# A change to a kernel

A Trainium2 kernel in raw Bass. Each change is traced through the code before it is run; then its result is given, and at the end why.

## The inputs

From the reference program:

~~~python
kernel_name = 'mk_adj_ffn_d1_adj_r2_26b363'
_drawn_inputs = setup_inputs
def setup_inputs(seed: int=0):
    np.random.seed(seed)
    _w = jnp.asarray
    def _rec_inputs():
        import jax
        import jax.numpy as jnp
        _gk = jax.random.key(seed)
        x = -0.0005207 + 1.001 * jax.random.normal(jax.random.fold_in(_gk, 1), (32, 256, 256), jnp.float32)
        _a = jax.random.bernoulli(jax.random.fold_in(_gk, 2), 0.015625, (32, 256, 256))
        adj = _a.astype(jnp.int32)
        return (x, adj)
    x, adj = _rec_inputs()
    def _L0_gnn_setup():
        import jax, jax.numpy as jnp
        import numpy as np
        NEG_INF = -1e+30
        NEG_SLOPE = 0.2
        key = jax.random.key(seed)
        k1, k2, k3, k4, k5 = jax.random.split(key, 5)
        B, N, D, H = (2, 1024, 256, 8)
        k = D // H
        return {'x': jax.random.normal(k1, (B, N, D), dtype=jnp.float32), 'A': jax.random.randint(k2, (B, N, N), 0, 2, dtype=jnp.int32), 'W_proj': jax.random.normal(k3, (D, D), dtype=jnp.float32) * (1.0 / np.sqrt(D)), 'W_att': jax.random.normal(k4, (H, 2 * k), dtype=jnp.float32) * (1.0 / np.sqrt(2 * k)), 'b_att': jax.random.normal(k5, (H,), dtype=jnp.float32) * 0.01}
    _L0_gnn_all = _L0_gnn_setup()
    _L0_gnn_in = {k: v for k, v in _L0_gnn_all.items() if k in ('W_proj', 'W_att', 'b_att')}
    del _L0_gnn_all
    def _L0_ffn_setup():
        import jax, jax.numpy as jnp
        import numpy as np
        B, C, IN_LEN, OUT_LEN, E, TOP_K, N_I = (1, 4096, 256, 256, 8, 2, 16)
        key = jax.random.key(seed)
        ks = jax.random.split(key, 8)
        w = lambda k, shape, sc=0.02: jax.random.normal(k, shape, dtype=jnp.float32) * sc
        return {'x': jax.random.normal(ks[0], (B, C, IN_LEN), dtype=jnp.float32), 'Ins_tk': jax.random.normal(ks[1], (B, N_I, OUT_LEN), dtype=jnp.float32), 'gate_w': w(ks[2], (IN_LEN, E)), 'expert_w': w(ks[3], (E, IN_LEN, OUT_LEN)), 'expert_b': jnp.zeros((E, OUT_LEN), dtype=jnp.float32), 'gamma_w': w(ks[4], (E, OUT_LEN)), 'beta_w': w(ks[5], (E, OUT_LEN, OUT_LEN)), 'rmod_w': w(ks[6], (OUT_LEN, E))}
    _L0_ffn_all = _L0_ffn_setup()
    _L0_ffn_in = {k: v for k, v in _L0_ffn_all.items() if k in ('Ins_tk', 'gate_w', 'expert_w', 'expert_b', 'gamma_w', 'beta_w', 'rmod_w')}
    del _L0_ffn_all
    return {'x': x, 'adj': adj, 'L0_gnn_W_proj': _L0_gnn_in['W_proj'], 'L0_gnn_W_att': _L0_gnn_in['W_att'], 'L0_gnn_b_att': _L0_gnn_in['b_att'], 'L0_ffn_Ins_tk': _L0_ffn_in['Ins_tk'], 'L0_ffn_gate_w': _L0_ffn_in['gate_w'], 'L0_ffn_expert_w': _L0_ffn_in['expert_w'], 'L0_ffn_expert_b': _L0_ffn_in['expert_b'], 'L0_ffn_gamma_w': _L0_ffn_in['gamma_w'], 'L0_ffn_beta_w': _L0_ffn_in['beta_w'], 'L0_ffn_rmod_w': _L0_ffn_in['rmod_w']}
def setup_inputs(seed=0):
    import zlib
    import numpy as np
    out = dict(_drawn_inputs(seed))
    spreads = {'L0_ffn_expert_b': (0.0, 0.8)}
    factors = {'L0_gnn_b_att': 22.269,
     'L0_ffn_Ins_tk': 2.781,
     'L0_ffn_gate_w': 3.451,
     'L0_ffn_expert_w': 8.0,
     'L0_ffn_gamma_w': 8.0,
     'L0_ffn_beta_w': 2.882,
     'L0_ffn_rmod_w': 6.505}
    for name, (base, spread) in spreads.items():
        noise = np.random.default_rng([zlib.crc32(name.encode()), seed]).standard_normal(out[name].shape)
        drawn = base * np.exp(spread * noise) if base else spread * noise
        out[name] = jnp.asarray(drawn.astype(out[name].dtype))
    for name, factor in factors.items():
        out[name] = (out[name] * factor).astype(out[name].dtype)
    return out
~~~

## The kernel

This version passes the check below. Parts that the changes do not touch are left out, as marked.

~~~python
from contextlib import ExitStack
import concourse.bass as bass
from concourse import mybir
F32 = mybir.dt.float32
F32R = mybir.dt.float32r
BF16 = mybir.dt.bfloat16
I32 = mybir.dt.int32
ALU = mybir.AluOpType
ACT = mybir.ActivationFunctionType
AX = mybir.AxisListType
P = 128
EPS = 1e-5
SLOPE = 0.2
MASKED = -1e30
SENTINEL = -3e38
BOUND = 30.0
AR = 2
RING = 8
PARTS = 3
LAG = 5
FILL = 4
def program(nc, x, adj, W_proj, W_att, b_att, ins_tk, gate_w, expert_w, expert_b, gamma_t, beta_w, rmod_w, out):
    G, N, D = x.shape
    H, two_k = W_att.shape
    KH = two_k // 2
    E = gate_w.shape[1]
    NI = ins_tk.shape[1]
    T = N // P
    K = D // P
    HA = 2 * H
    X1 = KH + 1
    assert T == 2 and K == 2 and H * KH == D and D == N and E == 8 and G % 2 == 0
    row_dram = nc.dram_tensor("row_dram", [2, H * N], F32, kind="Internal").ap()
    with ExitStack() as ctx:
        def sb(name, shape, dt=F32):
            return ctx.enter_context(nc.sbuf_tensor(name, shape, dt))
        def bank(name, n=1):
            return ctx.enter_context(nc.psum_tensor(name, [P, 512] if n == 1 else [P, n, 512], F32))
        def sem(name):
            return ctx.enter_context(nc.semaphore(name))
        x_all = sb("x_all", [P, G, T, D])
# ... lines 42 to 46 left out
        ident = sb("ident", [P, P])
# ... lines 48 to 60 left out
        Q = big[:, :, :, :].rearrange("p k e d -> p (k e d)").bitcast(BF16).rearrange("p (b u h i) -> p b u h i", b=2, u=T, h=H)
# ... lines 62 to 70 left out
        insm = sb("insm", [P, K])
        gam_all = sb("gam_all", [P, E])
        gam_col = sb("gam_col", [E, 1])
        rgam = sb("rgam", [P, E])
        expb = sb("expb", [E, D])
        eye = sb("eye", [P, E, E])
        insd = sb("insd", [P, K, E, 3, E])
        gamd = sb("gamd", [E, 3, E])
# ... lines 79 to 83 left out
        V = Vr[0:E, :]
        stats = sb("stats", [P, T, 6])
        mv = sb("mv", [P, T, 2])
        vare = sb("vare", [P, T])
        mhalf = sb("mhalf", [P, T])
        rstd = sb("rstd", [P, T])
# ... lines 90 to 148 left out
        bT, bX, bS = bank("bT"), bank("bX"), bank("bS")
        bR = bank("bR", 2)
        bE = [bank(f"bE{i}") for i in range(3)]
        pT, pA, pB, pC = bT, bX, bS, bR[:, 0]
        pE = [bR[:, 1], *bE]
        names = """id_zero id_one eye16 consts w_in att_in small_in exp_in beta_in watt_prod watt_sum wp_hi wp_lo
            insm_mm insm_sb mod_mm mod_sb diag gate_hi gate_lo exp_scaled exp_hi exp_lo bet_mm v_raw v_hi v_lo v_sel v_sb
            wsq_d wsq_mm bnd_max bnd_ok flag_d x_in adj_in"""
        fast_names = """a_stats a_mv a_var a_rstd a_xn a_xT a_hi a_lo a_xp a_ev a_src a_beta a_mb a_mT a_mneg a_rT a_row
            row_out abc_in b_q b_thr b_t b_rho b_xe b_p0 b_r b_p1 b_p2 b_sum b_S b_Sb
            r_mm r_t0 r_n r_e r_ds r_rd r_o r_z r_x1
            c_stats c_mv c_var c_rstd c_xn c_xT c_hi c_lo c_lT c_lTs c_lb c_lg c_m8 c_vals c_lgm c_rep c_sel c_ex c_sum
            c_rec c_es c_cmb c_ch c_cl c_c3 c_cT c_cTs
            d_mm d_dve d_act d_link d_pool f_fin f_out"""
        slow_names = """stats_d mv_d vare_d rstd_d xn_d xT_mm xTh_d xTl_d xp_mm xh_d asrc_d adst_d mask1 mask2
            bc_mm vmax_d top1 top2 t_d l_d prob_d pT_mm pT_d o_mm rrow_d att_d x1_d
            fstats_d fmv_d fvare_d frstd_d fxn_d fxT_mm fxTh_d fxTl_d lg_mm lg_d m8_d vals_d rep_d sel_d nmx_d ex_d
            rex_d cmb_d cT_mm cT_d v_mm base_d e_mm e_acc out_d"""
        s = {n: sem(n) for n in (names + " " + fast_names).split()}
        s.update(zip(slow_names.split(), (s[n] for n in fast_names.split())))
        assert len(slow_names.split()) <= len(fast_names.split())
        def held(eng, name, value, const=("id_one", 2)):
            if isinstance(value, int):
                eng.wait_ge(s[name], value)
            else:
                register = eng.to_reg(value)
                eng.wait_ge(s[const[0]], const[1])
                eng.wait_ge(s[name], register)
        def fast_path(eng):
            eng.wait_ge(s["flag_d"], 1)
            return eng.value_load(flag[0:1, 0:1], min_val=0, max_val=1)
        def iterations(eng, body, end=G):
            def graphs(it):
                return [it - i if 0 <= it - i < G else None for i in range(LAG + 1)]
            for it in range(LAG + 1):
                body(it % 2, *graphs(it))
            with eng.Fori(LAG + 1, end, 2) as it:
                body(0, *(it - i for i in range(LAG + 1)))
                body(1, *(it + 1 - i for i in range(LAG + 1)))
            for it in range(end, G + LAG):
                body(it % 2, *graphs(it))
        def following(a):
            return None if a is None or (isinstance(a, int) and a + 1 == G) else a + 1
        block = ctx.enter_context(nc.Block())
        @block.sync
        def _(sp):
            def load_x(g, slot):
                sp.dma_start(x_all[:, slot], x[g].rearrange("(p t) d -> p t d", t=T)).then_inc(s["x_in"], 16)
            def load_adj(g, slot):
                sp.dma_start(adj_ring[:, slot], adj[g].rearrange("(p t) n -> p t n", t=T)).then_inc(s["adj_in"], 16)
            sp.dma_start(Wp[:, :, 0:D], W_proj.rearrange("(k p) o -> p k o", p=P)).then_inc(s["w_in"], 16)
            sp.dma_start(Watt[:, :, :, :].rearrange("p h c k -> p (h c k)"),
                         W_att.rearrange("h k -> (h k)").partition_broadcast(P)).then_inc(s["att_in"], 16)
            sp.dma_start(batt[:, :], b_att.partition_broadcast(P)).then_inc(s["att_in"], 16)
            load_x(0, 0)
            load_adj(0, 0)
            load_x(1, 1)
            sp.dma_start(insr[:, :], ins_tk[0]).then_inc(s["small_in"], 16)
            sp.dma_start(gate[:, :, :], gate_w.rearrange("(k p) e -> p k e", p=P)).then_inc(s["small_in"], 16)
            sp.dma_start(rmod[:, :, :], rmod_w.rearrange("(k p) e -> p k e", p=P)).then_inc(s["small_in"], 16)
            sp.dma_start(gammaT[:, :, :], gamma_t.rearrange("(k p) e -> p k e", p=P)).then_inc(s["small_in"], 16)
            sp.dma_start(expb[:, :], expert_b).then_inc(s["small_in"], 16)
            for k in range(K):
                sp.dma_start(big[:, k], expert_w[:, k * P:(k + 1) * P].rearrange("e p d -> p e d")).then_inc(s["exp_in"], 16)
            for k in range(K):
                sp.dma_start(beta_sb[:, k], beta_w[:, k * P:(k + 1) * P].rearrange("e p d -> p e d")).then_inc(s["beta_in"], 16)
            def body(par, a, b, r, c, d, f):
                if a is not None and not (isinstance(a, int) and a + 2 >= G):
                    sp.wait_ge(s["x_in"], (a + 2) * 16)
                    load_x(a + 2, (a + 2) % RING)
                if a is not None and not (isinstance(a, int) and a + 1 == G):
                    sp.wait_ge(s["adj_in"], (a + 1) * 16)
                    if not isinstance(a, int) or a >= 1:
                        sp.wait_ge(s["a_mb"], a)
                    load_adj(a + 1, 1 - par)
                if a is not None:
                    sp.wait_ge(s["a_row"], a + 1)
                    sp.dma_start(row_dram[par].rearrange("(h i) -> h i", h=H), arow[:, :]).then_inc(s["row_out"], 16)
                    sp.wait_ge(s["row_out"], (a + 1) * 16)
                    sp.dma_start(abc[:, par], row_dram[par].partition_broadcast(P)).then_inc(s["abc_in"], 16)
                if f is not None:
                    sp.wait_ge(s["f_fin"], f + 1)
                    sp.dma_start(out[f].rearrange("(p t) d -> p t d", t=T), acc2[:, 1 - par]).then_inc(s["f_out"], 16)
            with sp.If(fast_path(sp) == 1):
                iterations(sp, body, G - 4)
                sp.wait_ge(s["f_out"], G * 16)
            with sp.Else():
                sp.sem_inc(s["out_d"], 16)
                sp.wait_ge(s["bet_mm"], 1)
                for first, last in ((1, AR), (AR, G)):
                    with sp.Fori(first, last) as g:
                        if first == AR:
                            sp.wait_ge(s["x_in"], g * 16)
                            load_x(g, g)
                        sp.wait_ge(s["w_in"], 16)
                        sp.wait_ge(s["adj_in"], g * 16)
                        if first == AR:
                            sp.wait_ge(s["mask1"], (g - AR + 1) * T)
                        load_adj(g, g % AR)
                with sp.Fori(0, G) as g:
                    sp.wait_ge(s["e_acc"], (g + 1) * T * E)
                    sp.dma_start(out[g].rearrange("(p t) d -> p t d", t=T), acc[:, :, :]).then_inc(s["out_d"], 16)
                sp.wait_ge(s["out_d"], (G + 1) * 16)
        @block.gpsimd
        def _(pool):
# ... lines 254 to 264 left out
            pool.affine_select(out=ident[:, :], in_=ident[:, :], compare_op=ALU.not_equal, fill=1.0, base=0,
                               pattern=[[-1, P]], channel_multiplier=1).then_inc(s["id_one"], 1)
            pool.affine_select(out=eye[:, :, :], in_=eye[:, :, :], compare_op=ALU.not_equal, fill=1.0, base=0,
                               pattern=[[1, E], [-1, E]], channel_multiplier=0).then_inc(s["id_one"], 1)
            pool.affine_select(out=rowsel[:, 0:1], in_=rowsel[:, 0:1], compare_op=ALU.is_gt, fill=0.0, base=2 * E,
                               pattern=[[0, 1]], channel_multiplier=-1).then_inc(s["id_one"], 1)
            pool.affine_select(out=rowsel[:, 1:2], in_=rowsel[:, 1:2], compare_op=ALU.is_ge, fill=0.0, base=-2 * E,
                               pattern=[[0, 1]], channel_multiplier=1).then_inc(s["id_one"], 1)
            pool.wait_ge(s["id_one"], 4)
            pool.tensor_copy(ident16[:, :], ident[:, :]).then_inc(s["eye16"], 1)
            def rsqrt(pre, g, m, v, o):
                held(pool, pre + "_mv", (g + 1) * T)
                pool.tensor_scalar(v[:, :], m[:, :, 1], EPS, 1.0, ALU.add, ALU.mult).then_inc(s[pre + "_var"], 1)
                pool.wait_ge(s[pre + "_var"], g + 1)
                pool.tensor_tensor(o[:, :], v[:, :], mhalf[:, :], ALU.pow).then_inc(s[pre + "_rstd"], 1)
            def expert_scaled():
                pool.wait_ge(s["exp_in"], 16 * K)
                pool.wait_ge(s["mod_sb"], 3)
                for half in range(2):
                    es = slice(half * E // 2, (half + 1) * E // 2)
                    pool.tensor_tensor(big[:, :, es, :], big[:, :, es, :],
                                       gam_all[:, es].unsqueeze(1).unsqueeze(3).broadcast_to([P, K, E // 2, D]), ALU.mult).then_inc(s["exp_scaled"], 1)
            def fold(t, g, q):
                y = ybuf[:, 2 * t:2 * t + 2]
                pool.wait_ge(s["d_act"], g * 4 + 3 + t)
                pool.tensor_tensor(y[:, 0], y[:, 0], y[:, 1], ALU.add).then_inc(s["d_pool"], 1)
                pool.wait_ge(s["d_pool"], g * 4 + 2 * t + 1)
                pool.tensor_tensor(yfold[:, q, t, :], y[:, 0, 0, :], y[:, 0, 1, :], ALU.add).then_inc(s["d_pool"], 1)
            def body(par, a, b, r, c, d, f):
                other = 1 - par
                xe_t = xe[:, :, :, :, :].rearrange("p t h c k -> p t (h c k)")
                def weighed():
                    pool.wait_ge(s["a_ev"], (b + 1) * T)
                    pool.wait_ge(s["a_beta"], b + 1)
                    if not (isinstance(b, int) and b == 0):
                        pool.wait_ge(s["b_p2"], b)
                    pool.tensor_tensor(xe[:, :, :, :, :].rearrange("p t h c k -> p (t h) c k"),
                                       xh1[:, other].rearrange("p t h k -> p (t h) k").unsqueeze(2).broadcast_to([P, T * H, 2, X1]),
                                       beta2[:, :, :, :].rearrange("p t h c -> p (t h) c").unsqueeze(3).broadcast_to([P, T * H, 2, X1]),
                                       ALU.mult).then_inc(s["b_xe"], 1)
                def quotient(t):
                    pool.wait_ge(s["r_rd"], r * T + t + 1)
                    pool.tensor_tensor(oo[:, t, :].rearrange("p (h k) -> p h k", h=H), nn[:, t, :, 0:KH],
                                       rden[:, t, :].unsqueeze(2).broadcast_to([P, H, KH]), ALU.mult).then_inc(s["r_o"], 1)
                if b is not None:
                    weighed()
                if c is not None:
                    rsqrt("c", c, mv2, vare2, rstd2)
                if f is not None:
                    fold(1, f, other)
                if r is not None:
                    quotient(0)
                if b is not None:
                    pool.wait_ge(s["b_p0"], b + 1)
                    pool.tensor_tensor(xe_t, xe_t, xp[:, other, :, 0, :], ALU.subtract).then_inc(s["b_r"], 1)
                    if not (isinstance(b, int) and b == 0):
                        pool.wait_ge(s["b_S"], b)
                    pool.tensor_tensor(xsum[:, :, :], xh1[:, other, 0, :, 0:KH], xh1[:, other, 1, :, 0:KH], ALU.add).then_inc(s["b_sum"], 1)
                if b is not None:
                    pool.wait_ge(s["b_p1"], b + 1)
                    pool.tensor_tensor(xp[:, other, :, 2, :], xe_t, xp[:, other, :, 1, :], ALU.subtract).then_inc(s["b_p2"], 1)
                if r is not None:
                    quotient(1)
                if d is not None:
                    fold(0, d, par)
                if following(a) is not None:
                    if a is not None:
                        pool.wait_ge(s["a_xn"], (a + 1) * T)
                    rsqrt("a", following(a), mv, vare, rstd)
            with pool.If(fast_path(pool) == 1):
                rsqrt("a", 0, mv, vare, rstd)
                expert_scaled()
                iterations(pool, body, G - 2)
            with pool.Else():
                expert_scaled()
                with pool.Fori(0, G) as g:
                    mv_done = pool.to_reg((g + 1) * T)
                    pool.wait_ge(s["id_zero"], 2)
                    pool.wait_ge(s["mv_d"], mv_done)
                    pool.tensor_scalar(vare[:, :], mv[:, :, 1], EPS, None, ALU.add).then_inc(s["vare_d"], 1)
                    pool.wait_ge(s["vare_d"], g + 1)
                    pool.tensor_tensor(rstd[:, :], vare[:, :], mhalf[:, :], ALU.pow).then_inc(s["rstd_d"], 1)
                with pool.Fori(0, G) as g:
                    mv_done = pool.to_reg((g + 1) * T)
                    pool.wait_ge(s["id_zero"], 2)
                    pool.wait_ge(s["fmv_d"], mv_done)
                    pool.tensor_scalar(vare[:, :], mv[:, :, 1], EPS, None, ALU.add).then_inc(s["fvare_d"], 1)
                    pool.wait_ge(s["fvare_d"], g + 1)
                    pool.tensor_tensor(rstd[:, :], vare[:, :], mhalf[:, :], ALU.pow).then_inc(s["frstd_d"], 1)
        @block.scalar
        def _(act):
            act.preload_act_table(ACT.Exp)
            def expert_upper():
                for half in range(2):
                    es = slice(half * E // 2, (half + 1) * E // 2)
                    act.wait_ge(s["exp_scaled"], half + 1)
                    for k in range(K):
                        ins = act.activation(Weh[:, k, es, :].rearrange("p e d -> p (e d)"),
                                             big[:, k, es, :].rearrange("p e d -> p (e d)"), ACT.Copy)
                    ins.then_inc(s["exp_hi"], 1)
            def body(par, a, b, r, c, d, f):
                other = 1 - par
                def scaled(k, y):
                    if d is None:
                        return
                    q, t = (k - 1) // T, (k - 1) % T
                    act.wait_ge(s["d_mm"], d * 9 + k + 1)
                    act.wait_ge(s["c_cmb"], d + 1)
                    if not (isinstance(d, int) and d == 0):
                        act.wait_ge(s["d_pool"], (d - 1) * 4 + 2 * (t + 1))
                    for i in range(2):
                        ins = act.activation(ybuf[:, y, i, :], bE[k % 3][:, i * D:(i + 1) * D], ACT.Copy,
                                             scale=cmb2[:, par, t, 2 * q + i:2 * q + i + 1])
                    ins.then_inc(s["d_act"], 1)
                def evacuate(t):
                    act.wait_ge(s["a_xp"], a * T + t + 1)
                    act.activation(xh1[:, par, t, :, 0:KH], bX[:, 0:D].rearrange("p (h k) -> p h k", h=H), ACT.Copy)
                    act.activation(ab[:, par, t, :], bX[:, D:D + HA], ACT.Copy).then_inc(s["a_ev"], 1)
                def part(i, ready):
                    act.wait_ge(s[ready], b + 1)
                    act.activation(xp[:, other, :, i, :], xe[:, :, :, :, :].rearrange("p t h c k -> p t (h c k)"),
                                   ACT.Copy).then_inc(s[f"b_p{i}"], 1)
# ... lines 387 to 473 left out
                        act.wait_ge(s["nmx_d"], g * T + t + 1)
                        act.activation(ex[:, t, :], lg[:, t, 0:E], ACT.Exp, bias=nmx[:, t:t + 1], accum_out=exs[:, t:t + 1]).then_inc(s["ex_d"], 1)
                    act.wait_ge(s["cT_mm"], g + 1)
                    act.activation(cT[:, :, :].rearrange("e t n -> e (t n)"), pB[0:E, 0:N], ACT.Copy).then_inc(s["cT_d"], 1)
        @block.vector
        def _(dve):
            dve.wait_ge(s["w_in"], 16)
            dve.wait_ge(s["att_in"], 32)
            n = 0
            for k in range(K):
                for c in range(2):
                    if n:
                        dve.wait_ge(s["watt_sum"], n)
                    dve.tensor_tensor(wprod[:, :, :], Wp[:, k, 0:D].rearrange("p (h k) -> p h k", h=H), Watt[:, :, c, :],
                                      ALU.mult).then_inc(s["watt_prod"], 1)
                    n += 1
                    dve.wait_ge(s["watt_prod"], n)
                    dve.tensor_reduce(Wp[:, k, D + c * H:D + (c + 1) * H], wprod[:, :, :], AX.X, ALU.add).then_inc(s["watt_sum"], 1)
            dve.wait_ge(s["watt_sum"], n)
            dve.tensor_tensor(wsq[:, :, :], Wp[:, :, D:D + HA], Wp[:, :, D:D + HA], ALU.mult).then_inc(s["wsq_d"], 1)
            dve.tensor_copy(Wph[:, :, :], Wp[:, :, :]).then_inc(s["wp_hi"], 1)
            dve.wait_ge(s["wp_hi"], 1)
# ... lines 496 to 502 left out
            dve.wait_ge(s["bnd_ok"], 2)
            dve.tensor_tensor(flag[:, :], bnd[:, 2:3], bnd[:, 3:4], ALU.mult).then_inc(s["flag_d"], 1)
            dve.wait_ge(s["small_in"], 16 * 5)
            dve.tensor_copy(gateh[:, :, :], gate[:, :, :]).then_inc(s["gate_hi"], 1)
            dve.wait_ge(s["gate_hi"], 1)
            dve.tensor_tensor(gatel[:, :, :], gate[:, :, :], gateh[:, :, :].bitcast(F32), ALU.subtract).then_inc(s["gate_lo"], 1)
            dve.wait_ge(s["insm_mm"], 1)
            dve.tensor_copy(insm[:, :], bS[:, 0:K]).then_inc(s["insm_sb"], 1)
            dve.wait_ge(s["mod_mm"], 1)
            dve.tensor_copy(gam_all[:, :], bS[:, 16:16 + E]).then_inc(s["mod_sb"], 1)
            dve.tensor_copy(rgam[:, :], bS[:, 32:32 + E]).then_inc(s["mod_sb"], 1)
            dve.tensor_copy(gam_col[:, :], bS[0:E, 48:49]).then_inc(s["mod_sb"], 1)
            dve.wait_ge(s["mod_sb"], 3)
            dve.wait_ge(s["id_one"], 4)
            for k in range(K):
                dve.tensor_scalar(insd[:, k], eye[:, :, :].unsqueeze(2).broadcast_to([P, E, 3, E]), insm[:, k:k + 1], None,
                                  ALU.mult).then_inc(s["diag"], 1)
            dve.tensor_scalar(gamd[:, :, :], ident[0:E, 0:E].unsqueeze(1).broadcast_to([E, 3, E]), gam_col[:, 0:1], None,
                              ALU.mult).then_inc(s["diag"], 1)
            def expert_lower(half):
                es = slice(half * E // 2, (half + 1) * E // 2)
                dve.wait_ge(s["exp_hi"], half + 1)
                dve.tensor_tensor(Wel[:, :, es, :], big[:, :, es, :], Weh[:, :, es, :].bitcast(F32), ALU.subtract).then_inc(s["exp_lo"], 1)
            def v_rows():
                dve.wait_ge(s["bet_mm"], 1)
                dve.tensor_copy(Vr[:, :], bE[0][0:3 * E, 0:D]).then_inc(s["v_raw"], 1)
                dve.wait_ge(s["v_raw"], 1)
                dve.tensor_copy(Vh[:, :], Vr[:, :]).then_inc(s["v_hi"], 1)
                dve.wait_ge(s["v_hi"], 1)
                dve.tensor_tensor(Vl[:, :], Vr[:, :], Vh[:, :].bitcast(F32), ALU.subtract).then_inc(s["v_lo"], 1)
                dve.wait_ge(s["v_lo"], 1)
                dve.tensor_scalar(Vl[:, :], Vl[:, :], rowsel[:, 1:2], None, ALU.mult).then_inc(s["v_sel"], 1)
                dve.wait_ge(s["v_sel"], 1)
                dve.scalar_tensor_tensor(V3[:, :], Vh[:, :].bitcast(F32), rowsel[:, 0:1], Vl[:, :], ALU.mult, ALU.add).then_inc(s["v_sb"], 1)
            def moments(t, g, ready, rows, st, pre):
                held(dve, ready, rows)
                dve.bn_stats(st[:, t, :], x_all[:, g % RING, t, :]).then_inc(s[pre + "_stats"], 1)
            def mean_variance(g, st, m, pre):
                held(dve, pre + "_stats", (g + 1) * T)
                for t in range(T):
                    dve.bn_aggr(m[:, t, :], st[:, t, :]).then_inc(s[pre + "_mv"], 1)
            def body(par, a, b, r, c, d, f):
                other = 1 - par
                def targets(pair):
                    if b is None:
                        return
                    dve.wait_ge(s["b_t"], b * 4 + pair + 1)
                    dve.wait_ge(s["b_thr"], b + 1)
                    dve.tensor_tensor(Q[:, other, :, 2 * pair:2 * pair + 2, :], tb[:, :, 2 * pair:2 * pair + 2, :],
                                      thr[:, :, :].unsqueeze(2).broadcast_to([P, T, 2, N]), ALU.is_le).then_inc(s["b_q"], 1)
                def expert(k, half, number, before):
                    if d is None:
                        return
                    q, t = (k - 1) // T, (k - 1) % T
                    if half == 0:
                        dve.wait_ge(s["d_mm"], d * 9 + k + 1)
                        dve.wait_ge(s["d_dve"], d * 5 + before)
                    else:
                        dve.wait_ge(s["d_link"], d * 4 + number - 1)
                    dve.scalar_tensor_tensor(acc2[:, par, t, :], bE[k % 3][:, half * D:(half + 1) * D],
                                             cmb2[:, par, t, 2 * q + half:2 * q + half + 1], acc2[:, par, t, :], ALU.mult,
                                             ALU.add).then_inc(s["d_dve" if half else "d_link"], 1)
                sums = bR[:, :, 0:H * X1].rearrange("p f (h c) -> p f h c", c=2 * X1)
                def scaled_sums(t):
                    if r is None:
                        return
                    dve.wait_ge(s["r_mm"], r * T + t + 1)
                    dve.wait_ge(s["b_rho"], r + 1)
                    dve.tensor_tensor(nt[:, t].rearrange("p (f h) k -> p f h k", f=2), sums[:, :, :, 0:X1],
                                      rho[:, par, t, :].rearrange("p (f h) -> p f h", f=2).unsqueeze(3).broadcast_to([P, 2, H // 2, X1]),
                                      ALU.mult).then_inc(s["r_t0"], 1)
                def row_sums(t):
                    if r is None:
                        return
                    dve.wait_ge(s["r_t0"], r * T + t + 1)
                    dve.tensor_tensor(nn[:, t].rearrange("p (f h) k -> p f h k", f=2), sums[:, :, :, X1:2 * X1],
                                      nt[:, t].rearrange("p (f h) k -> p f h k", f=2), ALU.subtract).then_inc(s["r_n"], 1)
                def empty_rows(t):
                    if r is None:
                        return
                    dve.wait_ge(s["r_n"], r * T + t + 1)
                    dve.tensor_scalar(emp[:, t, :], nn[:, t, 0, KH:X1], 0.0, None, ALU.is_equal).then_inc(s["r_e"], 1)
                def denominators(t):
                    if r is None:
                        return
                    dve.wait_ge(s["r_e"], r * T + t + 1)
                    dve.tensor_scalar(dsum[:, t, :], nn[:, t, :, KH], emp[:, t, :], None, ALU.add).then_inc(s["r_ds"], 1)
                def row_weights(t):
                    if r is None:
                        return
                    dve.wait_ge(s["r_ds"], r * T + t + 1)
                    dve.reciprocal(rden[:, t, :], dsum[:, t, :]).then_inc(s["r_rd"], 1)
                def with_mean(t):
                    if r is None:
                        return
                    dve.wait_ge(s["r_o"], r * T + t + 1)
                    dve.wait_ge(s["b_Sb"], r + 1)
                    dve.scalar_tensor_tensor(oo[:, t, :], sbc[:, par, :], emp[:, t, :], oo[:, t, :], ALU.mult, ALU.add).then_inc(s["r_z"], 1)
                def row_out(t):
                    if r is None:
                        return
                    dve.wait_ge(s["r_z"], r * T + t + 1)
                    dve.scalar_tensor_tensor(x_all[:, r % RING, t, :], oo[:, t, :], 0.0, x_all[:, r % RING, t, :], ALU.max,
                                             ALU.add).then_inc(s["r_x1"], 1)
                def normalise(t, g, to, m, rs, pre):
                    if g is None:
                        return
                    if t == 0:
                        dve.wait_ge(s[pre + "_rstd"], g + 1)
                    dve.tensor_scalar(to[:, t, :], x_all[:, g % RING, t, :], m[:, t, 0:1], rs[:, t:t + 1], ALU.subtract,
                                      ALU.mult).then_inc(s[pre + "_xn"], 1)
                def lower(g, hi, lo, pre):
                    dve.wait_ge(s[pre + "_hi"], g + 1)
                    dve.tensor_tensor(lo.rearrange("p k t n -> p (k t n)"), bT[:, :],
                                      hi.rearrange("p k t n -> p (k t n)").bitcast(F32), ALU.subtract).then_inc(s[pre + "_lo"], 1)
                def neighbour_mask():
                    dve.wait_ge(s["adj_in"], (a + 1) * 16)
                    for t in range(T):
                        ins = dve.tensor_scalar(mb[:, t], adj_ring[:, par, t, :].rearrange("p (q u) -> p u q", u=T), 0, None, ALU.is_gt)
                    ins.then_inc(s["a_mb"], 1)
                def source_terms():
                    dve.wait_ge(s["a_ev"], (a + 1) * T)
                    dve.tensor_tensor(asrc2[:, par], ab[:, par, :, 0:H], batt[:, :].unsqueeze(1).broadcast_to([P, T, H]),
                                      ALU.add).then_inc(s["a_src"], 1)
                def base():
                    dve.wait_ge(s["d_mm"], d * 9 + 1)
                    if not (isinstance(d, int) and d <= 1):
                        dve.wait_ge(s["f_out"], (d - 1) * 16)
                    dve.tensor_tensor(acc2[:, par], bE[0][:, :].rearrange("p (t d) -> p t d", t=T), x_all[:, d % RING],
                                      ALU.add).then_inc(s["d_dve"], 1)
                def router_logits():
                    if c is None:
                        return
                    dve.wait_ge(s["c_lb"], c + 1)
                    dve.tensor_tensor(lg[:, :, 0:E], bS[:, 0:T * E].rearrange("p (t e) -> p t e", t=T),
                                      rgam[:, :].unsqueeze(1).broadcast_to([P, T, E]), ALU.add).then_inc(s["c_lg"], 1)
                def best():
                    if c is None:
                        return
                    held(dve, "c_lg", c + 1)
                    for t in range(T):
                        dve.max(m8[:, t, :], lg[:, t, 0:E]).then_inc(s["c_m8"], 1)
                def shifted():
                    if c is None:
                        return
                    dve.wait_ge(s["c_m8"], (c + 1) * T)
                    dve.tensor_tensor(lgm[:, :, :], lg[:, :, 0:E], m8[:, :, 0:1].broadcast_to([P, T, E]), ALU.subtract).then_inc(s["c_lgm"], 1)
                    dve.tensor_copy(vals[:, :, 0:2], m8[:, :, 0:2]).then_inc(s["c_vals"], 1)
                def without_best():
                    if c is None:
                        return
                    held(dve, "c_vals", c + 1)
                    for t in range(T):
                        dve.match_replace(rep[:, t, 0:14], vals[:, t, :], lg[:, t, 0:14], SENTINEL).then_inc(s["c_rep"], 1)
                def selection():
                    if c is None:
                        return
                    dve.wait_ge(s["c_rep"], (c + 1) * T)
                    dve.tensor_tensor(sel[:, :, :], rep[:, :, 0:E], lg[:, :, 0:E], ALU.not_equal).then_inc(s["c_sel"], 1)
                    dve.wait_ge(s["c_ex"], c + 1)
                    dve.tensor_reduce(exs[:, :], ex[:, :, :], AX.X, ALU.add).then_inc(s["c_sum"], 1)
                    dve.wait_ge(s["c_sel"], c + 1)
                    dve.tensor_tensor(exsel[:, :, :], ex[:, :, :], sel[:, :, :], ALU.mult).then_inc(s["c_es"], 1)
                def over_sum():
                    if c is None:
                        return
                    dve.wait_ge(s["c_sum"], c + 1)
                    dve.reciprocal(rex[:, :], exs[:, :]).then_inc(s["c_rec"], 1)
                def combine():
                    if c is None:
                        return
                    dve.wait_ge(s["c_es"], c + 1)
                    dve.wait_ge(s["c_rec"], c + 1)
                    dve.tensor_tensor(cmb2[:, other], exsel[:, :, :], rex[:, :].unsqueeze(2).broadcast_to([P, T, E]),
                                      ALU.mult).then_inc(s["c_cmb"], 1)
                def weights_upper():
                    if c is None:
                        return
                    dve.wait_ge(s["c_cmb"], c + 1)
                    dve.tensor_copy(c3[:, :, 0, :].bitcast(F32R), cmb2[:, other]).then_inc(s["c_ch"], 1)
                def weights_lower():
                    if c is None:
                        return
                    dve.wait_ge(s["c_ch"], c + 1)
                    dve.tensor_tensor(c3[:, :, 1, :], cmb2[:, other], c3[:, :, 0, :], ALU.subtract).then_inc(s["c_cl"], 1)
                    dve.tensor_copy(c3[:, :, 2, :], c3[:, :, 0, :]).then_inc(s["c_c3"], 1)
                for t in range(T):
                    normalise(t, a, xn, mv, rstd, "a")
                if b is not None:
                    dve.wait_ge(s["a_mneg"], b + 1)
                    if not (isinstance(b, int) and b == 0):
                        dve.wait_ge(s["b_q"], b * 4)
                    dve.tensor_scalar(thr[:, :, :], mtn[:, other], 1.0, SENTINEL, ALU.add, ALU.mult).then_inc(s["b_thr"], 1)
                if c is not None:
                    for t in range(T):
                        moments(t, c, "r_x1", (c + 1) * T, stats2, "c")
                if a is not None:
                    neighbour_mask()
                if c is not None:
                    mean_variance(c, stats2, mv2, "c")
                if d is not None:
                    base()
                if a is not None:
                    lower(a, xTh[:, :, :, :], xTl[:, :, :, :], "a")
                scaled_sums(0)
# ... lines 708 to 714 left out
                if f is not None:
                    dve.wait_ge(s["d_pool"], (f + 1) * 4)
                    dve.wait_ge(s["d_dve"], (f + 1) * 5)
                    dve.tensor_tensor(acc2[:, other], acc2[:, other], yfold[:, other], ALU.add).then_inc(s["f_fin"], 1)
                if c is not None:
                    lower(c, fTh[:, other], fTl[:, other], "c")
# ... lines 721 to 759 left out
                if isinstance(a, int) and a == 0:
                    expert_lower(0)
                    expert_lower(1)
                if isinstance(a, int) and a == FILL - 1:
                    v_rows()
            with dve.If(fast_path(dve) == 1):
                for t in range(T):
                    moments(t, 0, "x_in", 16, stats, "a")
                mean_variance(0, stats, mv, "a")
                iterations(dve, body, G - 2)
            with dve.Else():
                expert_lower(0)
                expert_lower(1)
                v_rows()
                with dve.Fori(0, G) as g:
                    dve.wait_ge(s["x_in"], (g + 1) * 16)
                    for t in range(T):
                        dve.bn_stats(stats[:, t, :], x_all[:, g, t, :]).then_inc(s["stats_d"], 1)
                    for t in range(T):
                        stats_done = dve.to_reg(g * T + t + 1)
                        dve.wait_ge(s["id_one"], 2)
                        dve.wait_ge(s["stats_d"], stats_done)
                        dve.bn_aggr(mv[:, t, :], stats[:, t, :]).then_inc(s["mv_d"], 1)
                    dve.wait_ge(s["rstd_d"], g + 1)
                    for t in range(T):
                        dve.tensor_scalar(xn[:, t, :], x_all[:, g, t, :], mv[:, t, 0:1], rstd[:, t:t + 1], ALU.subtract,
                                          ALU.mult).then_inc(s["xn_d"], 1)
                    dve.wait_ge(s["xTh_d"], g + 1)
                    dve.tensor_tensor(xTl[:, :, :, :].rearrange("p k t n -> p (k t n)"), pT[:, :],
# ... lines 789 to 824 left out
                with dve.Fori(0, G) as g:
# ... lines 826 to 867 left out
                    for n in range(T * E):
# ... lines 869 to 873 left out
                        dve.scalar_tensor_tensor(acc[:, t, :], pE[b % 4][:, (n % 2) * D:(n % 2 + 1) * D], cmb[:, t, e:e + 1],
                                                 acc[:, t, :], ALU.mult, ALU.add).then_inc(s["e_acc"], 1)
        @block.tensor
        def _(pe):
            pe.wait_ge(s["consts"], 7)
            pe.wait_ge(s["id_one"], 4)
            pe.wait_ge(s["eye16"], 1)
            pe.wait_ge(s["wsq_d"], 1)
# ... lines 882 to 891 left out
            for k in range(K):
                pe.matmul(bS[:, 32:32 + E], insm[:, k:k + 1].broadcast_to([P, P]), rmod[:, k, :], start=k == 0, stop=k == K - 1)
            for k in range(K):
                mm = pe.matmul(bS[0:E, 48:49], gammaT[:, k, :], insm[:, k:k + 1], start=k == 0, stop=k == K - 1)
            mm.then_inc(s["mod_mm"], 1)
            pe.wait_ge(s["wp_lo"], 1)
            pe.wait_ge(s["mod_sb"], 3)
            pe.wait_ge(s["flag_d"], 1)
            def v_rows(piece):
                if piece == 0:
                    pe.wait_ge(s["beta_in"], 16 * K)
                    pe.wait_ge(s["diag"], K + 1)
                for e in range(piece * E // FILL, (piece + 1) * E // FILL):
                    for k in range(K):
                        pe.matmul(bE[0][0:3 * E, 0:D], insd[:, k, e].rearrange("p a b -> p (a b)"), beta_sb[:, k, e, :],
                                  start=e + k == 0, stop=False)
                if piece == FILL - 1:
                    pe.matmul(bE[0][0:3 * E, 0:D], gamd[:, :, :].rearrange("p a b -> p (a b)"), expb[:, :], start=False,
                              stop=True).then_inc(s["bet_mm"], 1)
            def body(par, a, b, r, c, d, f):
                other = 1 - par
                def three(out, hi, lo, whi, wlo, first=True, last=True):
                    for k in range(K):
                        for i, (p, w) in enumerate(((hi, whi), (hi, wlo), (lo, whi))):
                            mm = pe.matmul(out, p(k), w(k), start=k == 0 and i == 0, stop=k == K - 1 and i == 2)
                    return mm
# ... lines 918 to 963 left out
                def projection(t):
                    three(bX[:, 0:D + HA], lambda k: xTh[:, k, t, :], lambda k: xTl[:, k, t, :],
                          lambda k: Wph[:, k, :], lambda k: Wpl[:, k, :]).then_inc(s["a_xp"], 1)
                def turn(to, g, rows, ready, done):
                    pe.wait_ge(s[ready], (g + 1) * T)
                    for k in range(K):
                        for t in range(T):
                            mm = pe.transpose(to[:, (k * T + t) * P:(k * T + t + 1) * P], rows[:, t, k * P:(k + 1) * P], ident[:, :])
                    mm.then_inc(s[done], 1)
                def mask_turned():
                    pe.wait_ge(s["a_mb"], a + 1)
                    pe.wait_ge(s["a_row"], a + 1)
                    for u in range(T):
                        for t in range(T):
                            mm = pe.transpose(bS[:, 0:N].bitcast(BF16)[:, (u * T + t) * P:(u * T + t + 1) * P], mb[:, t, u, :], ident16[:, :])
                    mm.then_inc(s["a_mT"], 1)
                def logits():
                    if not (isinstance(c, int) and c == 0):
                        pe.wait_ge(s["c_cTs"], c)
                    else:
                        pe.wait_ge(s["a_mneg"], a)
                    if isinstance(c, int) and c == 0:
                        pe.wait_ge(s["gate_lo"], 1)
                    pe.wait_ge(s["c_lo"], c + 1)
                    three(bS[0:E, 0:N], lambda k: gateh[:, k, :], lambda k: gatel[:, k, :],
                          lambda k: fTh[:, other, k].rearrange("p t n -> p (t n)"),
                          lambda k: fTl[:, other, k].rearrange("p t n -> p (t n)")).then_inc(s["c_lT"], 1)
                def source_rows():
                    pe.wait_ge(s["a_src"], a + 1)
                    if c is not None:
                        held(pe, "c_lg", c + 1)
                    elif a:
                        pe.wait_ge(s["a_mneg"], a)
                    for t in range(T):
                        mm = pe.transpose(bS[0:H, t * P:(t + 1) * P], asrc2[:, par, t, :], ident[:, :])
                    mm.then_inc(s["a_rT"], 1)
                def node_mean():
                    if a is not None:
                        pe.wait_ge(s["a_ev"], (a + 1) * T)
                    pe.wait_ge(s["b_sum"], b + 1)
                    pe.matmul(bX[:, 0:D].rearrange("p (h k) -> p h k", h=H), mean_w[:, :], xsum[:, :, :],
                              start=True, stop=True).then_inc(s["b_S"], 1)
# ... lines 1006 to 1051 left out
                chunk(8)
                if isinstance(a, int) and a < FILL:
                    v_rows(a)
            with pe.If(fast_path(pe) == 1):
                iterations(pe, body)
            with pe.Else():
                for piece in range(FILL):
                    v_rows(piece)
                pe.wait_ge(s["v_sb"], 1)
                with pe.Fori(0, G) as g:
                    pe.wait_ge(s["xn_d"], (g + 1) * T)
                    for k in range(K):
                        for t in range(T):
# ... lines 1065 to 1121 left out
_INS = ["x", "adj", "L0_gnn_W_proj", "L0_gnn_W_att", "L0_gnn_b_att", "L0_ffn_Ins_tk", "L0_ffn_gate_w",
        "L0_ffn_expert_w", "L0_ffn_expert_b", "L0_ffn_gamma_w", "L0_ffn_beta_w", "L0_ffn_rmod_w"]
def kernel(**inputs):
# ... lines 1125 to 1129 left out
    for name in _INS:
# ... lines 1131 to 1133 left out
        args.append(nc.dram_tensor(f"in_{name}", a.shape, mybir.dt.from_np(a.dtype), kind="ExternalInput").ap())
    out = nc.dram_tensor("out", arrays["in_x"].shape, F32, kind="ExternalOutput").ap()
# ... lines 1136 to 1139 left out
~~~

## The check

Each version is built for the chip and then run in the instruction-level simulator with its race detector on. The run must end, and the outputs must be finite and agree with the reference within bounds. A version can fail by a data race, a semaphore race, a deadlock, NaN or inf, wrong values, a read of memory that it has not written, or a refusal by the build. The simulator fills memory that was never written with NaN and refuses most reads of bytes that still belong to an earlier tile. The race detector takes semaphore waits and drains, with what follows from them, as order. Queue order serves between TensorE's matmuls and transposes, except in the row-tile case below; on another engine it does not order a compute instruction's write after an earlier compute instruction's read, whatever the distance. It also counts as data races, when nothing orders them, two engines on one PSUM bank and 32-partition quadrant, reads included; two matmuls from different row tiles of one tiling mode into one bank and quadrant; and two Pool instructions in which different Q7 cores both read or both write the same 16 partitions, the cores being counted from each operand's start partition. A wait on an engine's compute instruction covers its earlier compute instructions. Most reads of SBUF or PSUM bytes last written under another tensor's name are refused, padding included.

## Change 1, to the kernel above

~~~diff
--- before.py
+++ after.py
@@ -18,7 +18,7 @@
 RING = 8
 PARTS = 3
 LAG = 5
-FILL = 4
+FILL = 3
 def program(nc, x, adj, W_proj, W_att, b_att, ins_tk, gate_w, expert_w, expert_b, gamma_t, beta_w, rmod_w, out):
     G, N, D = x.shape
     H, two_k = W_att.shape
@@ -154,12 +154,13 @@
         names = """id_zero id_one eye16 consts w_in att_in small_in exp_in beta_in watt_prod watt_sum wp_hi wp_lo
             insm_mm insm_sb mod_mm mod_sb diag gate_hi gate_lo exp_scaled exp_hi exp_lo bet_mm v_raw v_hi v_lo v_sel v_sb
             wsq_d wsq_mm bnd_max bnd_ok flag_d x_in adj_in"""
-        fast_names = """a_stats a_mv a_var a_rstd a_xn a_xT a_hi a_lo a_xp a_ev a_src a_beta a_mb a_mT a_mneg a_rT a_row
+        fast_names = """a_xn a_xT a_hi a_lo a_xp a_ev a_src a_beta a_mb a_mT a_mneg a_rT a_row
             row_out abc_in b_q b_thr b_t b_rho b_xe b_p0 b_r b_p1 b_p2 b_sum b_S b_Sb
             r_mm r_t0 r_n r_e r_ds r_rd r_o r_z r_x1
             c_stats c_mv c_var c_rstd c_xn c_xT c_hi c_lo c_lT c_lTs c_lb c_lg c_m8 c_vals c_lgm c_rep c_sel c_ex c_sum
             c_rec c_es c_cmb c_ch c_cl c_c3 c_cT c_cTs
-            d_mm d_dve d_act d_link d_pool f_fin f_out"""
+            d_mm d_dve d_act d_link d_pool f_fin f_out
+            a_stats a_mv a_var a_rstd"""
         slow_names = """stats_d mv_d vare_d rstd_d xn_d xT_mm xTh_d xTl_d xp_mm xh_d asrc_d adst_d mask1 mask2
             bc_mm vmax_d top1 top2 t_d l_d prob_d pT_mm pT_d o_mm rrow_d att_d x1_d
             fstats_d fmv_d fvare_d frstd_d fxn_d fxT_mm fxTh_d fxTl_d lg_mm lg_d m8_d vals_d rep_d sel_d nmx_d ex_d
@@ -196,13 +197,12 @@
                 sp.dma_start(x_all[:, slot], x[g].rearrange("(p t) d -> p t d", t=T)).then_inc(s["x_in"], 16)
             def load_adj(g, slot):
                 sp.dma_start(adj_ring[:, slot], adj[g].rearrange("(p t) n -> p t n", t=T)).then_inc(s["adj_in"], 16)
+            load_x(0, 0)
             sp.dma_start(Wp[:, :, 0:D], W_proj.rearrange("(k p) o -> p k o", p=P)).then_inc(s["w_in"], 16)
             sp.dma_start(Watt[:, :, :, :].rearrange("p h c k -> p (h c k)"),
                          W_att.rearrange("h k -> (h k)").partition_broadcast(P)).then_inc(s["att_in"], 16)
             sp.dma_start(batt[:, :], b_att.partition_broadcast(P)).then_inc(s["att_in"], 16)
-            load_x(0, 0)
             load_adj(0, 0)
-            load_x(1, 1)
             sp.dma_start(insr[:, :], ins_tk[0]).then_inc(s["small_in"], 16)
             sp.dma_start(gate[:, :, :], gate_w.rearrange("(k p) e -> p k e", p=P)).then_inc(s["small_in"], 16)
             sp.dma_start(rmod[:, :, :], rmod_w.rearrange("(k p) e -> p k e", p=P)).then_inc(s["small_in"], 16)
@@ -210,6 +210,8 @@
             sp.dma_start(expb[:, :], expert_b).then_inc(s["small_in"], 16)
             for k in range(K):
                 sp.dma_start(big[:, k], expert_w[:, k * P:(k + 1) * P].rearrange("e p d -> p e d")).then_inc(s["exp_in"], 16)
+            sp.wait_ge(s["x_in"], 16)
+            load_x(1, 1)
             for k in range(K):
                 sp.dma_start(beta_sb[:, k], beta_w[:, k * P:(k + 1) * P].rearrange("e p d -> p e d")).then_inc(s["beta_in"], 16)
             def body(par, a, b, r, c, d, f):
@@ -277,6 +279,7 @@
                 pool.tensor_scalar(v[:, :], m[:, :, 1], EPS, 1.0, ALU.add, ALU.mult).then_inc(s[pre + "_var"], 1)
                 pool.wait_ge(s[pre + "_var"], g + 1)
                 pool.tensor_tensor(o[:, :], v[:, :], mhalf[:, :], ALU.pow).then_inc(s[pre + "_rstd"], 1)
+            rsqrt("a", 0, mv, vare, rstd)
             def expert_scaled():
                 pool.wait_ge(s["exp_in"], 16 * K)
                 pool.wait_ge(s["mod_sb"], 3)
@@ -332,7 +335,6 @@
                         pool.wait_ge(s["a_xn"], (a + 1) * T)
                     rsqrt("a", following(a), mv, vare, rstd)
             with pool.If(fast_path(pool) == 1):
-                rsqrt("a", 0, mv, vare, rstd)
                 expert_scaled()
                 iterations(pool, body, G - 2)
             with pool.Else():
@@ -477,6 +479,16 @@
                     act.activation(cT[:, :, :].rearrange("e t n -> e (t n)"), pB[0:E, 0:N], ACT.Copy).then_inc(s["cT_d"], 1)
         @block.vector
         def _(dve):
+            def moments(t, g, ready, rows, st, pre):
+                held(dve, ready, rows)
+                dve.bn_stats(st[:, t, :], x_all[:, g % RING, t, :]).then_inc(s[pre + "_stats"], 1)
+            def mean_variance(g, st, m, pre):
+                held(dve, pre + "_stats", (g + 1) * T)
+                for t in range(T):
+                    dve.bn_aggr(m[:, t, :], st[:, t, :]).then_inc(s[pre + "_mv"], 1)
+            for t in range(T):
+                moments(t, 0, "x_in", 16, stats, "a")
+            mean_variance(0, stats, mv, "a")
             dve.wait_ge(s["w_in"], 16)
             dve.wait_ge(s["att_in"], 32)
             n = 0
@@ -508,17 +520,18 @@
             dve.tensor_tensor(gatel[:, :, :], gate[:, :, :], gateh[:, :, :].bitcast(F32), ALU.subtract).then_inc(s["gate_lo"], 1)
             dve.wait_ge(s["insm_mm"], 1)
             dve.tensor_copy(insm[:, :], bS[:, 0:K]).then_inc(s["insm_sb"], 1)
-            dve.wait_ge(s["mod_mm"], 1)
-            dve.tensor_copy(gam_all[:, :], bS[:, 16:16 + E]).then_inc(s["mod_sb"], 1)
-            dve.tensor_copy(rgam[:, :], bS[:, 32:32 + E]).then_inc(s["mod_sb"], 1)
-            dve.tensor_copy(gam_col[:, :], bS[0:E, 48:49]).then_inc(s["mod_sb"], 1)
-            dve.wait_ge(s["mod_sb"], 3)
-            dve.wait_ge(s["id_one"], 4)
-            for k in range(K):
-                dve.tensor_scalar(insd[:, k], eye[:, :, :].unsqueeze(2).broadcast_to([P, E, 3, E]), insm[:, k:k + 1], None,
+            def modulation():
+                dve.wait_ge(s["mod_mm"], 1)
+                dve.tensor_copy(gam_all[:, :], bS[:, 16:16 + E]).then_inc(s["mod_sb"], 1)
+                dve.tensor_copy(rgam[:, :], bS[:, 32:32 + E]).then_inc(s["mod_sb"], 1)
+                dve.tensor_copy(gam_col[:, :], bS[0:E, 48:49]).then_inc(s["mod_sb"], 1)
+                dve.wait_ge(s["mod_sb"], 3)
+                dve.wait_ge(s["id_one"], 4)
+                for k in range(K):
+                    dve.tensor_scalar(insd[:, k], eye[:, :, :].unsqueeze(2).broadcast_to([P, E, 3, E]), insm[:, k:k + 1], None,
+                                      ALU.mult).then_inc(s["diag"], 1)
+                dve.tensor_scalar(gamd[:, :, :], ident[0:E, 0:E].unsqueeze(1).broadcast_to([E, 3, E]), gam_col[:, 0:1], None,
                                   ALU.mult).then_inc(s["diag"], 1)
-            dve.tensor_scalar(gamd[:, :, :], ident[0:E, 0:E].unsqueeze(1).broadcast_to([E, 3, E]), gam_col[:, 0:1], None,
-                              ALU.mult).then_inc(s["diag"], 1)
             def expert_lower(half):
                 es = slice(half * E // 2, (half + 1) * E // 2)
                 dve.wait_ge(s["exp_hi"], half + 1)
@@ -534,13 +547,6 @@
                 dve.tensor_scalar(Vl[:, :], Vl[:, :], rowsel[:, 1:2], None, ALU.mult).then_inc(s["v_sel"], 1)
                 dve.wait_ge(s["v_sel"], 1)
                 dve.scalar_tensor_tensor(V3[:, :], Vh[:, :].bitcast(F32), rowsel[:, 0:1], Vl[:, :], ALU.mult, ALU.add).then_inc(s["v_sb"], 1)
-            def moments(t, g, ready, rows, st, pre):
-                held(dve, ready, rows)
-                dve.bn_stats(st[:, t, :], x_all[:, g % RING, t, :]).then_inc(s[pre + "_stats"], 1)
-            def mean_variance(g, st, m, pre):
-                held(dve, pre + "_stats", (g + 1) * T)
-                for t in range(T):
-                    dve.bn_aggr(m[:, t, :], st[:, t, :]).then_inc(s[pre + "_mv"], 1)
             def body(par, a, b, r, c, d, f):
                 other = 1 - par
                 def targets(pair):
@@ -698,6 +704,8 @@
                         moments(t, c, "r_x1", (c + 1) * T, stats2, "c")
                 if a is not None:
                     neighbour_mask()
+                if isinstance(a, int) and a == 0:
+                    modulation()
                 if c is not None:
                     mean_variance(c, stats2, mv2, "c")
                 if d is not None:
@@ -763,11 +771,9 @@
                 if isinstance(a, int) and a == FILL - 1:
                     v_rows()
             with dve.If(fast_path(dve) == 1):
-                for t in range(T):
-                    moments(t, 0, "x_in", 16, stats, "a")
-                mean_variance(0, stats, mv, "a")
                 iterations(dve, body, G - 2)
             with dve.Else():
+                modulation()
                 expert_lower(0)
                 expert_lower(1)
                 v_rows()
@@ -895,7 +901,6 @@
                 mm = pe.matmul(bS[0:E, 48:49], gammaT[:, k, :], insm[:, k:k + 1], start=k == 0, stop=k == K - 1)
             mm.then_inc(s["mod_mm"], 1)
             pe.wait_ge(s["wp_lo"], 1)
-            pe.wait_ge(s["mod_sb"], 3)
             pe.wait_ge(s["flag_d"], 1)
             def v_rows(piece):
                 if piece == 0:
@@ -989,6 +994,8 @@
                           lambda k: fTh[:, other, k].rearrange("p t n -> p (t n)"),
                           lambda k: fTl[:, other, k].rearrange("p t n -> p (t n)")).then_inc(s["c_lT"], 1)
                 def source_rows():
+                    if isinstance(a, int) and a == 0:
+                        pe.wait_ge(s["mod_sb"], 3)
                     pe.wait_ge(s["a_src"], a + 1)
                     if c is not None:
                         held(pe, "c_lg", c + 1)
@@ -1055,6 +1062,7 @@
             with pe.If(fast_path(pe) == 1):
                 iterations(pe, body)
             with pe.Else():
+                pe.wait_ge(s["mod_sb"], 3)
                 for piece in range(FILL):
                     v_rows(piece)
                 pe.wait_ge(s["v_sb"], 1)
~~~

### Trace

1. The hunks in order.
- `FILL` goes from 4 to 3: the slices of `v_rows(piece)` into bE[0], and the trip of DVE's `v_rows()`.
- `fast_names`: the four `a_stats a_mv a_var a_rstd` move to the end, which shifts the slow-name aliases.
- SP: `load_x(0, 0)` goes first. `load_x(1, 1)` goes after the expert loads, behind `sp.wait_ge(s["x_in"], 16)`.
- Pool: `rsqrt("a", 0, ...)` moves ahead of the branch (mv, vare, rstd, mhalf; a_mv, a_var, a_rstd).
- DVE: the statistics of graph 0 move to the head of the queue (x_all slot 0, stats, mv; x_in, a_stats, a_mv).
- DVE: the gam_all/rgam/gam_col/insd/gamd block becomes `modulation()`. It is called in trip 0 after `neighbour_mask()`, and at the head of Else (bS, mod_mm, mod_sb, diag).
- PE: the preamble's wait on mod_sb moves into `source_rows` at a == 0 and into Else.

2. FILL = 3. Does every expert get its matmuls? Bounds `piece * 8 // 3` give 0..2, 2..5 and 5..8, so all eight are covered once. `start=e + k == 0` fires once, in piece 0. The stop matmul and bet_mm fall in piece 2. DVE waits for bet_mm at the end of trip a = 2, and PE issues it at the end of its own trip 2. Trips 0 to 5 are Python-unrolled (LAG + 1 = 6), so `isinstance(a, int)` holds at a = 2.

3. Does anything else use bE[0] in trips 0 to 2? In the printed code its users are `base` and `expert`, both under d, and d = it - 4 is first 0 at trip 4. The group now closes one trip earlier, leaving trip 3 free. The PE wait that guards `chunk` against DVE's reading of bE[0] is left out, but the change gives it more slack. Else loops over `range(FILL)` and also covers 0..8.

4. Semaphore aliases. Do slow names now land on semaphores that are incremented before the branch? Slow names number 14 + 13 + 16 + 9 = 52. Fast names ahead of the moved four number 13 (a_), 14 (row_out to b_Sb), 9 (r_), 19 (c_stats to c_sum), which is 55 already. The 52nd is c_rep, so `zip` stops before a_stats. Had the four stayed in front, stats_d and mv_d would have begun nonzero in Else. The new order prevents that. The assert still holds. Row_out and abc_in, two DMA semaphores, pair with mask2 and bc_mm, used only in the other branch.

5. SP loads. `load_x(0, 0)` takes x_in to 16, SP waits for 16, then `load_x(1, 1)` takes it to 32. Can DVE's early wait for 16 be met by mixed increments of two loads? No: the second DMA is issued only after the full 16, as the Trainium skill on DMA semaphores asks for. Body a = 0 waits for 32 before loading graph 2, and a = 1 waits for 48. In Else, g = 2 waits for 32. The adjacency chain keeps its rule: load 0, wait for 16, load 1. The SP wait depends on a DMA alone and cannot hang.

6. DVE head. `moments` waits x_in 16, then writes stats[:, t]. `mean_variance` waits a_stats 2, then bn_aggr gives a_mv 2. The values are Python integers, so `held` needs no id_one wait. x_all slot 0 is fully landed. The next writer of stats is the graph 1 statistics in a left-out part of the body, after `normalise`. That waits a_rstd 1, which Pool raises after a_mv 2, so the earlier bn_aggr reads are covered.

7. Pool's early rsqrt. Who writes mhalf, and is it ordered? Its write is not printed. DVE's printed preamble has no such write and Pool's setup lines before the selects are left out. If it stands there, `pool.wait_ge(s["id_one"], 4)` comes after it and before rsqrt and covers earlier Pool instructions. The `pow` reads vare after `wait_ge(a_var, 1)`. The first op waits a_mv 2, fed by DVE from x_in alone. There is no cycle.

8. Does the slow path race? In Else, DVE rewrites mv while Pool's pre-branch rsqrt read of mv is not visibly waited for: `modulation` waits mod_mm, and PE got there from id_one and eye16, which precede that rsqrt. That is a real gap, but only if flag is 0. Estimate of the flag: a composed weight has variance about 32/(256·64) = 0.002, so a column of 256 has norm about 0.7. Times a normalised row of norm 16, that is about 11 per term; two terms stay near 23, with b_att near 0.2. BOUND is 30. The exact bound lines are left out, but the estimate favours the fast path on these inputs, so this gap is likely not executed.

9. Modulation in trip 0. What DVE waits for first: a_rstd 1 (step 7) and adj_in 16 (load_adj(0)). Then mod_mm, raised by PE in its preamble, which needs insm_sb, still in DVE's preamble. So it proceeds. Pool's `expert_scaled` waits mod_sb 3, having already given a_rstd. ACT's `expert_upper` waits Pool. DVE's later `lower` waits a_hi from ACT, but modulation comes before it. Wherever ACT calls `expert_upper`, DVE does not need ACT before modulation. No cycle.

10. PE's missing wait. Which PE writes could hit bS while DVE still reads columns 16:24, 32:40 and row 48? In trip 0, `turn` writes bT and `projection` writes bX. `source_rows` writes bS and now waits mod_sb 3 first. `mask_turned` writes bS but waits `a_row` 1, which follows from a_rT of `source_rows`. `logits` needs c, first at trip 3. `node_mean` writes bX. The bank is closed by the moved wait.

11. Other things that the old wait ordered. PE's gate operands have `gate_lo` in `logits`. insd and gamd have `diag` K + 1 = 3 in `v_rows(0)`: two plus one increments come from modulation. PE reaches that at the end of trip 0, and DVE's modulation needs nothing from that point. The bound's PSUM reads precede flag_d, which PE still awaits. wp_lo is still awaited.

12. Data of modulation. insm is written before insm_sb and read after mod_mm, which descends from it. eye and ident have id_one 4. rgam is read at trip 3 and gam_all by Pool after mod_sb 3. Operands and shapes are unchanged, and in Else `modulation()` precedes `expert_lower`, with PE waiting mod_sb 3 there.

13. Weighing. The only gap found is in the untaken slow branch. The riskiest access on the fast path is PE's first transpose into bS while DVE may read the modulation columns; `pe.wait_ge(s["mod_sb"], 3)` in `source_rows` closes it, with `a_row` holding back the mask transposes. The left-out mhalf write and flag bound leave some risk. The forecast is a pass.

Verdict before the run: it passes the check (chance of passing: 86 in 100).

### Result

The version passed the check.

## Why change 1 passed

A near version failed with a semaphore race:

~~~text
SemaphoreRace: DVE (I-1632) waits for semaphore $134 x_in >= 16, which can be met by SP (I-52) (incremented it to 16) and also by SP (I-57) (incremented it to 32): on hardware the wait may pass after either.
~~~

From that version to this one:

~~~diff
--- before.py
+++ after.py
@@ -204,5 +204,4 @@
             sp.dma_start(batt[:, :], b_att.partition_broadcast(P)).then_inc(s["att_in"], 16)
             load_adj(0, 0)
-            load_x(1, 1)
             sp.dma_start(insr[:, :], ins_tk[0]).then_inc(s["small_in"], 16)
             sp.dma_start(gate[:, :, :], gate_w.rearrange("(k p) e -> p k e", p=P)).then_inc(s["small_in"], 16)
@@ -212,4 +211,6 @@
             for k in range(K):
                 sp.dma_start(big[:, k], expert_w[:, k * P:(k + 1) * P].rearrange("e p d -> p e d")).then_inc(s["exp_in"], 16)
+            sp.wait_ge(s["x_in"], 16)
+            load_x(1, 1)
             for k in range(K):
                 sp.dma_start(beta_sb[:, k], beta_w[:, k * P:(k + 1) * P].rearrange("e p d -> p e d")).then_inc(s["beta_in"], 16)
~~~

The early statistics could most easily have broken. `moments(t, 0, "x_in", 16, stats, "a")` now opens DVE's queue, with no earlier wait on SP. SP now runs `sp.wait_ge(s["x_in"], 16)` before `load_x(1, 1)`, so only graph 0's load can raise `x_in` to 16.

The near version issued `load_x(1, 1)` with no such wait. Its message says that DVE (I-1632) waiting for 16 can be met by SP (I-52) or SP (I-57), likely the loads of graphs 0 and 1. The rule comes from the message. The Trainium skill's DMA page gives the chip's reason: engines finish independently, so two DMAs in flight on one semaphore can fill the count before the first has landed.

The kernel before the change also issued both loads unwaited. There the statistics came after `dve.wait_ge(s["small_in"], 16 * 5)`, whose DMAs SP issued after both loads. Likely the checker took that as covering them. The DMA page says that completion is not FIFO per issuing engine.

The moved `modulation()` holds because `source_rows` waits for `mod_sb` 3 before PE writes bS.

The trace in hindsight. The forecast was right. Step 5 decided it: the second load is issued only after the full 16. Step 10 closes bS, though its "row 48" is false: `gam_col` is read from `bS[0:E, 48:49]`, which is column 48 on partitions 0 to 7. The bank argument does not change.

Step 8 is false where it calls the slow path's `mv` "a real gap". In Else, DVE runs `expert_lower(0)`, waiting `exp_hi` 1. ACT raises that after `exp_scaled` 1, which Pool issues after its early `rsqrt`, so that wait covers the read before DVE rewrites `mv`. Step 13 repeats it as "The only gap found".

Step 4 recounts correctly: 52 slow names, and 55 fast names through c_sum already ahead of the moved four. Step 7 (the write of `mhalf`) and step 8's flag estimate rested on left-out lines. The pass settles that the `mhalf` read is accepted; it does not show which branch ran.

To carry over. When a consumer of a DMA is moved ahead of other waits, check whether another DMA on the same semaphore can be in flight at its wait; if so, and the wait is for less than the total of both, issue the second after the first full count or after the consumer's wait, or give it its own semaphore.
